# A change to a kernel

A Trainium2 kernel in raw Bass. Each change is traced through the code before it is run; then its result is given, and at the end why.

## The kernel

This version passes the check below. Parts that the changes do not touch are left out, as marked.

~~~python
import numpy as np
from contextlib import ExitStack
import concourse.bass as bass
from concourse import mybir
ALU = mybir.AluOpType
ACT = mybir.ActivationFunctionType
AX_X = mybir.AxisListType.X
F32 = mybir.dt.float32
F32R = mybir.dt.float32r
BF16 = mybir.dt.bfloat16
P = 128
B, L, D = 4, 1024, 256
NT = B * L // P
CH = L // P
NS = 64
M = 154
H, DH = 16, 16
HG = 4
NG = H // HG
IT = B * NG
KEYS = L + M
KP = 1184
KT = 10
F = 1024
# ... lines 25 to 29 left out
def tensors(nc, stack):
    def sb(name, shape, dtype=F32):
        return stack.enter_context(nc.sbuf_tensor(name, shape, dtype))
    def sem(name):
        return stack.enter_context(nc.semaphore(name))
    return sb, sem
def phase_convolution(nc, m, a):
    GR = 16
    NGR = D // GR
    RING = 4
    with ExitStack() as st:
        sb, sem = tensors(nc, st)
        U = sb("x_reversed", [P, NT, D])
        Y = sb("conv_out", [P, NT, D])
        TZ = sb("toeplitz", [P, RING, GR, P])
# ... lines 45 to 85 left out
        y_mm = sem("carry_matmul_done")
# ... lines 87 to 273 left out
        sb, sem = tensors(nc, st)
# ... lines 275 to 306 left out
def phase_projections(nc, m, a):
    SLOTS = 4
    with ExitStack() as st:
        sb, sem = tensors(nc, st)
# ... lines 311 to 319 left out
        ld = sem("weights_loaded")
        wsp = sem("weights_split")
        ones = sem("ones_ready")
# ... lines 323 to 334 left out
        done = [0] * SLOTS
        before = []
        for n, (kind, mt, c0, cols) in enumerate(plan):
# ... lines 338 to 341 left out
        def _(sp):
# ... lines 343 to 345 left out
            for n, (kind, mt, c0, cols) in enumerate(plan):
                s = n % SLOTS
                sp.wait_ge(p3, n + 1)
                for hg in range(2):
                    rows = parts[64 * hg:64 * hg + 64, s, :, :]
# ... lines 351 to 362 left out
        def _(gp):
# ... lines 364 to 374 left out
        def _(act):
# ... lines 376 to 397 left out
        def _(v):
# ... lines 399 to 412 left out
        def _(pe):
            pe.wait_ge(wsp, 4)
            for n, (kind, mt, c0, cols) in enumerate(plan):
# ... lines 416 to 418 left out
                xh, xl = (ch, cl) if kind == "c" else (m.x1h, m.x1l)
                for i, (kt, wt, xt) in enumerate((kt, wt, xt) for kt in range(2)
                                                 for wt, xt in ((wh, xl), (wl, xh), (wh, xh))):
                    mm = nc.tensor.matmul(m.ps[:, n % 4, 0:cols], wt[:, kt, w0:w0 + P], xt[:, kt, c0:c0 + cols],
                                          start=(i == 0), stop=(i == 5))
                mm.then_inc(qk_mm, 1)
            for n, (b, t, rows) in enumerate(v_plan):
                if n >= 4:
                    pe.wait_ge(v_cp, n - 3)
                if t < CH:
                    xh, xl, c0 = m.x1h, m.x1l, L * b + P * t
                else:
                    xh, xl, c0 = ch, cl, M * b + P * (t - CH)
                for i, (kt, wt, xt) in enumerate((kt, wt, xt) for kt in range(2)
                                                 for wt, xt in ((wh, xl), (wl, xh), (wh, xh))):
                    mm = nc.tensor.matmul(m.ps[0:rows, 4 + n % 4, 0:D], xt[:, kt, c0:c0 + rows],
                                          wt[:, kt, 2 * D:3 * D], start=(i == 0), stop=(i == 5))
                mm.then_inc(v_mm, 1)
# ... lines 437 to 439 left out
        for kt in range(4 * (c + 1)):
# ... lines 441 to 443 left out
def max_plan():
    units = []
    for h in range(HG):
        for i in range(CH):
# ... lines 448 to 454 left out
            units += [(h, i, c, pc) for c, pc in enumerate(chunks)]
    return units
TERMS = ((0, 0), (0, 1), (1, 0), (0, 2), (2, 0), (1, 1))
TR = 16 * len(TERMS)
# ... lines 459 to 470 stand in the diff
        mxp = sb("max_partial", [P, HG * CH, 3])
        negm = sb("minus_max", [P, HG * CH])
        rst = sb("minus_max_rest", [P, HG * CH])
        M3 = sb("minus_max_parts", [P, 3, HG * CH], BF16)
        MT = sb("minus_max_rows", [3 * HG * CH, P], BF16)
        ini = sem("constants_ready")
        ld = [sem(f"step_loaded_{s}") for s in range(S)]
        mr = [sem(f"max_rows_loaded_{s}") for s in range(S)]
# ... lines 479 to 481 left out
        t_mm = sem("small_transpose_done")
        mt_rd = sem("max_rows_ready")
        mw = sem("max_rows_written")
        s_mm = sem("score_pair_done")
        e_dn = sem("exp_pair_done")
        k_dn = sem("pair_masked")
        p_dn = sem("pv_step_done")
        o_cp = sem("pv_bank_read")
        r_dn = sem("inverse_ready")
        o_rd = sem("out_ready")
        turn = sem("waits_carried")
        o_wr = [sem(f"out_written_{c}") for c in range(2)]
        steps = score_plan()
# ... lines 495 to 511 stand in the diff
                for t, (pq, pk) in enumerate(TERMS):
                    sp.dma_start(Q[s][DH * t:DH * t + DH, :, :],
                                 m.q_dram[n, :, pq, :].rearrange("(h r) l -> r h l", r=DH)).then_inc(ld[s], 16)
                    sp.dma_start(K[s][DH * t:DH * t + DH, :, 0:KEYS],
                                 m.k_dram[n, :, pk, 0:KEYS].rearrange("(h r) l -> r h l", r=DH)).then_inc(ld[s], 16)
                sp.dma_start(V[s][:, 0:KT - 1, :],
                             m.v_dram[n, 0:P * (KT - 1), :].rearrange("(t p) c -> p t c", p=P)).then_inc(ld[s], 16)
                sp.dma_start(V[s][0:M - P, KT - 1, :],
                             m.v_dram[n, P * (KT - 1):P * (KT - 1) + M - P, :]).then_inc(ld[s], 16)
            def max_rows(n, s):
                sp.wait_ge(mt_rd, n + 1)
                sp.dma_start(m.max_dram[:, :], MT[:, :]).then_inc(mw, 16)
# ... lines 524 to 562 stand in the diff
        @blk.scalar
# ... lines 564 to 586 stand in the diff
                v.memset(K[s][TR:MR, :, :], 1.0).then_inc(ini, 1)
            v.sem_inc(o_rd, 1)
            v.wait_ge(ini, 1 + S)
            def unit(n, u):
                h, i, c, pieces = units[u]
                v.wait_ge(nat, n * NU + u + 1)
                width = pieces[-1][0] + pieces[-1][2]
                j = CH * h + i
                v.tensor_reduce(mxp[:, j, c:c + 1], m.ps[:, u % 2, 0:width], AX_X, ALU.max).then_inc(red, 1)
            def maximum(n):
                v.wait_ge(red, (n + 1) * NU)
                v.tensor_reduce(negm[:, :], mxp[:, :, :], AX_X, ALU.max, negate=True).then_inc(mx, 1)
                v.wait_ge(mx, n * 5 + 1)
                v.tensor_copy(M3[:, 0, :], negm[:, :]).then_inc(mx, 1)
                v.wait_ge(mx, n * 5 + 2)
                v.tensor_tensor(rst[:, :], negm[:, :], M3[:, 0, :], ALU.subtract).then_inc(mx, 1)
                v.wait_ge(mx, n * 5 + 3)
                v.tensor_copy(M3[:, 1, :], rst[:, :]).then_inc(mx, 1)
                v.wait_ge(mx, n * 5 + 4)
                v.tensor_tensor(M3[:, 2, :], rst[:, :], M3[:, 1, :], ALU.subtract).then_inc(mx, 1)
            def max_rows(n, s, use, first=False):
                v.wait_ge(t_mm, 1 if first else n * 3)
                if not first:
# ... lines 610 to 616 stand in the diff
                v.reciprocal(rc[:, :, :], q[:, :, :, DH]).then_inc(r_dn, 1)
                v.wait_ge(r_dn, 2 * n + c + 1)
                v.wait_ge(o_wr[c], n * 16 + 16)
                v.tensor_tensor(O[:, c, :, :, :], q[:, :, :, 0:DH],
                                rc[:, :, :].unsqueeze(3).to_broadcast([P, 4, HG, DH]), ALU.mult).then_inc(o_rd, 1)
            for u in range(NU):
# ... lines 623 to 645 stand in the diff
                    pe.wait_ge(red, n * NU + u - 1)
                bank = u % 2
                for col, k0, kn, masked in pieces:
                    mm = nc.tensor.matmul(m.ps[:, bank, col:col + kn], Q[s][0:TR, h, P * i:P * i + P],
                                          K[s][0:TR, h, k0:k0 + kn], start=True, stop=not masked)
                    if masked:
                        mm = nc.tensor.matmul(m.ps[:, bank, col + kn - P:col + kn], m.ident_bf[:, :],
                                              m.mask_bf[:, :], start=False, stop=True)
                mm.then_inc(nat, 1)
            def max_rows(n, first=False):
                pe.wait_ge(mx, n * 5 + 5)
                if not first:
# ... lines 658 to 689 stand in the diff
                if si in diag:
                    pe.wait_ge(k_dn, n * 2 * len(diag) + 2 * diag.index(si) + 2)
                first = kt == 0
                last = kt == KT - 1
                if first:
                    pe.wait_ge(o_cp, 2 * n + c + 1)
                if rows < P:
# ... lines 697 to 703 stand in the diff
            pe.wait_ge(ld[0], LOADS)
# ... lines 705 to 728 stand in the diff
        sb, sem = tensors(nc, st)
        w = sb("wout", [P, 2, D])
        wh = sb("wout_high", [P, 2, D], F32R)
        wl = sb("wout_low", [P, 2, D], F32R)
# ... lines 733 to 740 left out
        ld = sem("wout_loaded")
# ... lines 742 to 758 left out
        blk = st.enter_context(nc.Block())
        @blk.sync
        def _(sp):
            sp.dma_start(w[:, :, :], a["Wout"].rearrange("(k p) n -> p k n", p=P)).then_inc(ld, 16)
            def store(g):
                sp.wait_ge(x2r, 4 * g + 4)
                sp.dma_start(m.x2_dram[512 * g:512 * g + 512, :].rearrange("(t p) d -> p t d", p=P),
                             m.x1[:, 4 * g:4 * g + 4, :]).then_inc(x_wr, 16)
                sp.wait_ge(x_cp, 2 * g + 2)
                sp.dma_start(m.x2t_dram[:, 512 * g:512 * g + 512].rearrange("(k p) t -> p k t", p=P),
                             xt[:, g % 2, :, :]).then_inc(t_wr[g % 2], 16)
# ... lines 770 to 783 left out
        def _(gp):
# ... lines 785 to 788 left out
        def _(act):
# ... lines 790 to 808 left out
        def _(v):
# ... lines 810 to 837 left out
        def _(pe):
            def in_transposes(g):
                pe.wait_ge(o_ld[g % 2], 64 * (g // 2 + 1))
                for kt in range(2):
                    if g >= 1:
                        pe.wait_ge(ol_r, 2 * g - 1 + kt)
                    for q in range(4):
                        mm = nc.tensor.transpose(
                            m.ps[:, kt, P * q:P * q + P],
                            o[:, g % 2, q, 2 * kt:2 * kt + 2, :].rearrange("p g d -> p (g d)"), m.ident[:, :])
                    mm.then_inc(tr, 1)
            def out_transposes(g):
                for kt in range(2):
# ... lines 851 to 853 left out
                    for q in range(4):
                        mm = nc.tensor.transpose(m.ps[:, 6 + kt, P * q:P * q + P],
                                                 m.x1[:, 4 * g + q, P * kt:P * kt + P], m.ident[:, :])
                    mm.then_inc(x_tr, 1)
            pe.wait_ge(wsp, 2)
            in_transposes(0)
            for g in range(NB):
                if g + 1 < NB:
                    in_transposes(g + 1)
                pe.wait_ge(ol_r, 2 * g + 2)
                for j in range(2):
                    if g >= 2:
                        pe.wait_ge(z_r, 2 * g - 3 + j)
                    for q in range(2 * j, 2 * j + 2):
                        for i, (kt, x, y) in enumerate((kt, x, y) for kt in range(2)
                                                       for x, y in ((ol, wh), (oh, wl), (oh, wh))):
                            mm = nc.tensor.matmul(m.ps[:, 2 + 2 * (g % 2) + j, D * (q % 2):D * (q % 2) + D],
                                                  x[:, g % 2, kt, P * q:P * q + P], y[:, kt, :],
                                                  start=(i == 0), stop=(i == 5))
                    mm.then_inc(pj, 1)
                if g >= 1:
                    out_transposes(g - 1)
            out_transposes(NB - 1)
def weight_stream(nc, m, st, tag, jobs, done):
    RING = 2
# ... lines 879 to 900 stand in the diff
        sb, sem = tensors(nc, st)
        w1 = [sb(f"w1_{p}", [P, 2, F], F32R) for p in ("high", "low")]
        w2 = [sb(f"w2_{p}", [P, 2, F], F32R) for p in ("high", "low")]
        h1 = [sb(f"h1_{p}", [P, 8, F], F32R) for p in ("high", "low")]
        s1 = sb("w1_scale", [P, 8])
# ... lines 906 to 908 left out
        xh = sb("x2_high", [P, 2, 512], F32R)
        xl = sb("x2_low", [P, 2, 512], F32R)
        g = sb("silu_out", [P, 2, 512])
        h = sb("gated", [P, 2, 512])
        hh = sb("gated_high", [P, 2, 8, 512], F32R)
        hl = sb("gated_low", [P, 2, 8, 512], F32R)
        y = sb("gelu_out", [P, 4, 512])
        sc = sem("scales_loaded")
        w_dn = sem("weight_rows_split")
# ... lines 918 to 921 left out
        g_r = sem("silu_ready")
        h_r = sem("gated_ready")
        hh_r = sem("gated_high_ready")
        hl_r = sem("gated_low_ready")
        y_mm = sem("hidden_tile_done")
        y_r = sem("gelu_ready")
        y_wr = [sem(f"gelu_written_{i}") for i in range(4)]
        jobs = []
# ... lines 930 to 940 stand in the diff
                    down(i * 2 + p, p)
            up(NB - 1, 1)
            down(NB - 2, 0)
            down(NB - 1, 1)
        @blk.sync
        def _(sp):
            for t, n in ((s1, "w1_s"), (s2, "w2_s"), (s3, "h1_s")):
                sp.dma_start(t[:, :], a[n]).then_inc(sc, 16)
            sp.dma_start(x[:, :, :], m.x2t_dram[:, 0:512].rearrange("(k p) t -> p k t", p=P)).then_inc(x_ld, 16)
            w_sync(sp)
            x2t = m.x2t_dram.rearrange("(k p) (b t) -> b p k t", p=P, t=512)
            with sp.Fori(1, NB) as t:
                sp.wait_ge(x_lo, t)
                sp.dma_start(x[:, :, :], x2t[t, :, :, :]).then_inc(x_ld, 16)
# ... lines 955 to 966 stand in the diff
            act.sem_inc(y_r, 4)
            for s in range(4):
                act.sem_inc(y_wr[s], 16)
            act.wait_ge(sc, 48)
            def up(t, p):
                act.wait_ge(x_ld, t * 16 + 16)
                act.wait_ge(u_mm, t * 8)
                act.activation(xh[:, :, :], x[:, :, :], ACT.Copy).then_inc(x_hi, 1)
                def high(mt):
                    act.wait_ge(h_r, t * 8 + (mt + 3))
                    act.activation(hh[:, p, mt, :], h[:, mt % 2, :], ACT.Copy).then_inc(hh_r, 1)
                for mt in range(8):
                    act.wait_ge(u_mm, t * 8 + (mt + 1))
                    act.wait_ge(h_r, t * 8 + (mt + 1))
                    act.activation(g[:, mt % 2, :], m.ps[:, 2 * (mt % 2), :], ACT.Silu,
                                   scale=s1[:, mt:mt + 1]).then_inc(g_r, 1)
                    if mt:
                        high(mt - 1)
                high(7)
            def down(t, p):
                for mt in range(8):
                    s = mt % 4
                    act.wait_ge(y_mm, t * 8 + (mt + 1))
                    act.wait_ge(y_wr[s], t * 32 + 16 * (mt // 4 + 1))
                    act.activation(y[:, s, :], m.ps[:, 4 + s, :], ACT.Gelu, scale=s3[:, mt:mt + 1]).then_inc(y_r, 1)
                    act.wait_ge(y_r, t * 8 + (mt + 5))
                    act.dma_start(hd[t, mt, :, :], y[:, s, :]).then_inc(y_wr[s], 16)
            block_loop(act, up, down)
            for s in range(4):
                act.wait_ge(y_wr[s], NB * 32 + 16)
# ... lines 997 to 1003 stand in the diff
                v.tensor_tensor(xl[:, :, :], x[:, :, :], xh[:, :, :].bitcast(F32), ALU.subtract).then_inc(x_lo, 1)
                for mt in range(8):
                    v.wait_ge(g_r, t * 8 + (mt + 1))
# ... lines 1007 to 1036 stand in the diff
        sb, sem = tensors(nc, st)
        h2 = [sb(f"h2_{p}", [P, 8, F], F32R) for p in ("high", "low")]
        w3 = [sb(f"w3_{p}", [P, 8, D], F32R) for p in ("high", "low")]
        s4 = sb("h2_scale", [P, 8])
        s5 = sb("w3_scale", [P, D])
        hs = sb("hidden_rows", [P, 4, 512])
        hh = sb("hidden_high", [P, 2, 8, 512], F32R)
        hl = sb("hidden_low", [P, 2, 8, 512], F32R)
        g = sb("gelu2_out", [P, 2, 512])
        gh = sb("gelu2_high", [P, 8, 512], F32R)
        gl = sb("gelu2_low", [P, 8, 512], F32R)
# ... lines 1048 to 1054 left out
        w_dn = sem("weight_rows_split_e")
        r_ld = [sem(f"hidden_row_loaded_{i}") for i in range(4)]
        hh_r = sem("hidden_high_ready")
        hl_r = sem("hidden_low_ready")
        y_mm = sem("hidden2_tile_done")
        g_r = sem("gelu2_ready")
        gh_r = sem("gelu2_high_ready")
        gl_r = sem("gelu2_low_ready")
        o_mm = sem("w3_block_done")
        x_ld = sem("x2_tiles_loaded")
        z_m = sem("scaled_ready")
# ... lines 1066 to 1070 left out
        o_r = sem("out_tiles_ready")
        turn = sem("waits_carried_e")
        o_wr = sem("out_written")
        jobs = []
# ... lines 1075 to 1081 stand in the diff
        blk = st.enter_context(nc.Block())
        def block_loop(eng, body):
            with eng.Fori(0, NB // 2 - 1) as i:
                for p in range(2):
                    body(i * 2 + p, p, True)
            body(NB - 2, 0, True)
            body(NB - 1, 1, False)
        @blk.sync
        def _(sp):
            sp.sem_inc(o_wr, 16)
            sp.dma_start(s4[:, :], a["h2_s"]).then_inc(sc, 16)
            sp.dma_start(s5[:, :], a["w3_s"].partition_broadcast(P)).then_inc(sc, 16)
            def rows(t):
                for k in range(8):
                    sp.wait_ge(hl_r, t * 8 + (k + 1))
                    sp.dma_start(hs[:, k % 4, :], hd[t, k, :, :]).then_inc(r_ld[k % 4], 16)
            rows(0)
            w_sync(sp)
            def body(t, p, more):
                sp.wait_ge(z_a, t + 1)
                sp.dma_start(x2[:, :, :], x2d[t, :, :, :]).then_inc(x_ld, 16)
                if more:
                    rows(t + 1)
                sp.wait_ge(o_r, t * 4 + 4)
                sp.dma_start(od[t, :, :, :], z[:, :, :]).then_inc(o_wr, 16)
            block_loop(sp, body)
            sp.wait_ge(o_wr, 16 * NB + 16)
        @blk.gpsimd
# ... lines 1110 to 1116 stand in the diff
                    gp.tensor_tensor(gl[:, mt, :], g[:, mt % 2, :], gh[:, mt, :].bitcast(F32),
                                     ALU.subtract).then_inc(gl_r, 1)
                gp.wait_ge(x_ld, t * 16 + 16)
                gp.wait_ge(z_m, t * 4 + 8)
                gp.tensor_tensor(z[:, :, :], z[:, :, :], x2[:, :, :], ALU.add).then_inc(z_a, 1)
            block_loop(gp, body)
        @blk.scalar
        def _(act):
            act.sem_inc(g_r, 4)
            def high(t, p, k):
                act.wait_ge(r_ld[k % 4], t * 32 + 16 * (k // 4 + 1))
                act.activation(hh[:, p, k, :], hs[:, k % 4, :], ACT.Copy).then_inc(hh_r, 1)
            for k in range(8):
                high(0, 0, k)
            act.wait_ge(sc, 32)
            def body(t, p, more):
                for mt in range(8):
                    act.wait_ge(y_mm, t * 8 + (mt + 1))
                    act.wait_ge(gl_r, t * 8 + (mt + 1))
                    act.activation(g[:, mt % 2, :], m.ps[:, mt % 4, :], ACT.Gelu, scale=s4[:, mt:mt + 1]).then_inc(g_r, 1)
                    if more:
                        high(t + 1, 1 - p, mt)
                act.wait_ge(ba, t * 4 + 4)
                act.activation(sd[:, :], mv[:, :, 1], ACT.Sqrt, bias=m.eps[:, 0:1]).then_inc(sq, 1)
            block_loop(act, body)
        @blk.vector
        def _(v):
            v.sem_inc(hl_r, 4)
            v.sem_inc(z_m, 4)
            def low(t, p, k):
                v.wait_ge(hh_r, t * 8 + (k + 1))
                v.tensor_tensor(hl[:, p, k, :], hs[:, k % 4, :], hh[:, p, k, :].bitcast(F32),
# ... lines 1149 to 1155 stand in the diff
                    v.wait_ge(g_r, t * 8 + (mt + 5))
                    v.tensor_copy(gh[:, mt, :], g[:, mt % 2, :]).then_inc(gh_r, 1)
                    if more:
                        low(t + 1, 1 - p, mt)
                v.wait_ge(o_mm, t + 1)
                v.wait_ge(o_wr, t * 16 + 16)
                for q in range(4):
                    v.tensor_tensor(z[:, q, :], m.ps[:, 4 + q, 0:D], s5[:, :], ALU.mult).then_inc(z_m, 1)
# ... lines 1164 to 1167 left out
                v.sem_inc(turn, 1)
# ... lines 1169 to 1172 left out
                v.wait_ge(rr, t + 1)
                for q in range(4):
                    v.tensor_scalar(z[:, q, :], z[:, q, :], mv[:, q, 0:1], rs[:, q:q + 1], ALU.subtract,
                                    ALU.mult).then_inc(o_r, 1)
# ... lines 1177 to 1201 stand in the diff
        def sb(name, shape, dtype=F32):
            return st.enter_context(nc.sbuf_tensor(name, shape, dtype))
        m.ps = st.enter_context(nc.psum_tensor("psum", [P, 8, 512], F32))
        m.ident = sb("ident", [P, P])
# ... lines 1206 to 1209 left out
        m.q_dram = nc.dram_tensor("q_scratch", [IT, HG * DH, 3, L], BF16).ap()
        m.k_dram = nc.dram_tensor("k_scratch", [IT, HG * DH, 3, KP], BF16).ap()
        m.v_dram = nc.dram_tensor("v_scratch", [IT, KT * P, HG * 32], F32).ap()
        m.o_dram = nc.dram_tensor("o_scratch", [IT, 2, P, 4, HG * DH], F32).ap()
# ... lines 1214 to 1217 left out
        with ExitStack() as st1:
# ... lines 1219 to 1221 left out
            with ExitStack() as st2:
                m.x1h = st2.enter_context(nc.sbuf_tensor("x1t_high", [P, 2, B * L], F32R))
                m.x1l = st2.enter_context(nc.sbuf_tensor("x1t_low", [P, 2, B * L], F32R))
# ... lines 1225 to 1268 left out
~~~

## The check

Each version is built for the chip and then run in the instruction-level simulator with its race detector on. The run must end, and the outputs must be finite and agree with the reference within bounds. A version can fail by a data race, a semaphore race, a deadlock, NaN or inf, wrong values, a read of memory that it has not written, or a refusal by the build. The simulator fills memory that was never written with NaN and refuses most reads of bytes that still belong to an earlier tile. The race detector takes semaphore waits and drains, with what follows from them, as order. Queue order serves between TensorE's matmuls and transposes, except in the row-tile case below; on another engine it does not order a compute instruction's write after an earlier compute instruction's read, whatever the distance. It also counts as data races, when nothing orders them, two engines on one PSUM bank and 32-partition quadrant, reads included; two matmuls from different row tiles of one tiling mode into one bank and quadrant; and two Pool instructions in which different Q7 cores both read or both write the same 16 partitions, the cores being counted from each operand's start partition. A wait on an engine's compute instruction covers its earlier compute instructions. Most reads of SBUF or PSUM bytes last written under another tensor's name are refused, padding included.

## Change 1, to the kernel above

~~~diff
--- before.py
+++ after.py
@@ -459,12 +459,16 @@
 MR = TR + 3
 def phase_attention(nc, m, a):
     S = 3
+    RP = 8
+    AHEAD = 2
+    ROT = 6
+    UPS = 4
     with ExitStack() as st:
         sb, sem = tensors(nc, st)
         Q = [sb(f"q_rows_{s}", [MR, HG, L], BF16) for s in range(S)]
         K = [sb(f"k_rows_{s}", [MR, HG, KP], BF16) for s in range(S)]
         V = [sb(f"v_rows_{s}", [P, KT, HG * 32]) for s in range(S)]
-        PR = sb("probabilities", [P, 4, 2, 512])
+        PR = sb("probabilities", [P, RP, 2, 512])
         OT = sb("out_transposed", [P, 2, 512])
         O = sb("out_heads", [P, 2, 4, HG, DH])
         rc = sb("denominator_inverse", [P, 4, HG])
@@ -495,17 +499,21 @@
         units = max_plan()
         NU, NSP = len(units), len(steps)
         NSC = 2 * NSP
-        MAXED = 14
+        assert NU == UPS * NSP
+        MAXED = NSP - ROT
         LOADS = 16 * 14
         diag = [si for si, (c, kt, rows, off) in enumerate(steps) if kt < CH and kt >= 4 * c]
-        def unit_range(si):
-            return range(NU * si // MAXED, NU * (si + 1) // MAXED) if si < MAXED else range(0)
+        def units_at(si, more, more2):
+            ahead, u = (1, UPS * (si + ROT)) if si < MAXED else (2, UPS * (si - MAXED))
+            return [(ahead, u + k) for k in range(UPS)] if (more if ahead == 1 else more2) else []
         blk = st.enter_context(nc.Block())
         def loop(eng, body):
-            with eng.Fori(0, (IT - 1) // S) as i:
-                for s in range(S):
-                    body(i * S + s, s, i, True)
-            body(IT - 1, (IT - 1) % S, (IT - 1) // S, False)
+            body(0, 0, 0, True, True, True)
+            with eng.Fori(0, (IT - 4) // S) as i:
+                for j in range(S):
+                    body(i * S + (j + 1), (j + 1) % S, i + (j + 1) // S, False, True, True)
+            for n in range(IT - 3, IT):
+                body(n, n % S, n // S, False, n < IT - 1, n < IT - 2)
         @blk.sync
         def _(sp):
             def load(n, s):
@@ -524,39 +532,39 @@
                 sp.wait_ge(mw, n * 16 + 16)
                 sp.dma_start(Q[s][TR:MR, :, :].rearrange("o h l -> o (h l)"),
                              m.max_dram.rearrange("(o k) p -> o (k p)", o=3)).then_inc(mr[s], 16)
-            def step(n, s, i, more, load_more):
-                if load_more:
-                    sp.wait_ge(p_dn, n * NSP + 2)
+            def store(n, c):
+                sp.wait_ge(o_rd, 2 * n + (c + 2))
+                sp.dma_start(m.o_dram[n, c, :, :, :],
+                             O[:, c, :, :, :].rearrange("p q h d -> p q (h d)")).then_inc(o_wr[c], 16)
+            def body(n, s, use, first, more, more2):
+                if more2:
+                    sp.wait_ge(p_dn, n * NSP + 4)
                     load(n + 2, (s + 2) % S)
-                for c in range(2):
-                    sp.wait_ge(o_rd, 2 * n + c + 2)
-                    sp.dma_start(m.o_dram[n, c, :, :, :],
-                                 O[:, c, :, :, :].rearrange("p q h d -> p q (h d)")).then_inc(o_wr[c], 16)
-                    if c == 0 and more:
-                        max_rows(n + 1, (s + 1) % S)
+                if not first:
+                    store(n - 1, 1)
+                store(n, 0)
+                if more:
+                    max_rows(n + 1, (s + 1) % S)
             for c in range(2):
                 sp.sem_inc(o_wr[c], 16)
             load(0, 0)
             load(1, 1)
             max_rows(0, 0)
-            with sp.Fori(0, 4) as i:
-                for s in range(S):
-                    step(i * S + s, s, i, True, True)
-            for n in range(12, IT):
-                step(n, n % S, n // S, n < IT - 1, n < IT - 2)
+            loop(sp, body)
+            store(IT - 1, 1)
             for c in range(2):
                 sp.wait_ge(o_wr[c], 16 * IT + 16)
         @blk.gpsimd
         def _(gp):
             gp.memset(mxp[:, :, :], LOWEST).then_inc(ini, 1)
-            def body(n, s, i, more):
+            def body(n, s, use, first, more, more2):
                 for d, si in enumerate(diag):
                     c, kt, rows, off = steps[si]
                     for pr in range(2):
                         u = 2 * si + pr
                         gp.wait_ge(e_dn, n * NSC + u + 3)
                         gp.sem_inc(turn, 1)
-                        blk_ = PR[:, u % 4, :, off:off + P]
+                        blk_ = PR[:, u % RP, :, off:off + P]
                         gp.affine_select(out=blk_, in_=blk_, compare_op=ALU.is_ge, fill=0.0, base=0,
                                          pattern=[[0, 2], [1, P]], channel_multiplier=-1).then_inc(k_dn, 1)
             loop(gp, body)
@@ -564,23 +572,25 @@
         def _(act):
             act.sem_inc(e_dn, 2)
             act.sem_inc(o_cp, 1)
-            def body(n, s, i, more):
-                def out_copy(c):
-                    act.wait_ge(p_dn, n * NSP + (6 if c == 0 else NSP) + 2)
-                    act.wait_ge(t_mm, 3 * n + 1 + c)
-                    act.activation(OT[:, c, :], m.ps[:, 6, :], ACT.Copy).then_inc(o_cp, 1)
+            def out_copy(n, c):
+                act.wait_ge(p_dn, n * NSP + ((6 if c == 0 else NSP) + 4))
+                act.wait_ge(t_mm, n * 3 + (c + 1))
+                act.activation(OT[:, c, :], m.ps[:, 6, :], ACT.Copy).then_inc(o_cp, 1)
+            def body(n, s, use, first, more, more2):
                 for si, (c, kt, rows, off) in enumerate(steps):
                     for pr in range(2):
                         u = 2 * si + pr
-                        act.wait_ge(s_mm, n * NSC + u + 1)
-                        act.wait_ge(p_dn, n * NSP + si + 1)
+                        act.wait_ge(s_mm, n * NSC + (u + 1))
+                        act.wait_ge(p_dn, n * NSP + (si + 1))
                         b0 = 2 + 2 * (u % 2)
-                        act.activation(PR[0:rows, u % 4, :, off:512], m.ps[0:rows, b0:b0 + 2, off:512],
+                        act.activation(PR[0:rows, u % RP, :, off:512], m.ps[0:rows, b0:b0 + 2, off:512],
                                        ACT.Exp).then_inc(e_dn, 1)
-                    if si == 6:
-                        out_copy(0)
-                out_copy(1)
+                        if pr == 0 and si == 5 + AHEAD:
+                            out_copy(n, 0)
+                        if pr == 0 and si == AHEAD - 1 and not first:
+                            out_copy(n - 1, 1)
             loop(act, body)
+            out_copy(IT - 1, 1)
         @blk.vector
         def _(v):
             for s in range(S):
@@ -610,7 +620,7 @@
                     ps_, pu = (s - 1) % S, use if s else use - 1
                     v.wait_ge(mr[ps_], (pu + 1) * 16)
                 v.tensor_copy(MT[:, :], m.ps[0:3 * HG * CH, 7, 0:P // 2].bitcast(BF16)).then_inc(mt_rd, 1)
-            def normalise(n, c, more):
+            def normalise(n, c, more=True):
                 v.wait_ge(t_mm, n * 3 + (2 if c == 0 else 4 if more else 3))
                 q = m.ps[:, 7, :].rearrange("p (q h e) -> p q h e", q=4, h=HG)
                 v.wait_ge(o_rd, 2 * n + c + 1)
@@ -623,23 +633,25 @@
                 unit(0, u)
             maximum(0)
             max_rows(0, 0, 0, first=True)
-            def body(n, s, i, more):
+            for u in range(UPS * ROT):
+                unit(1, u)
+            def body(n, s, use, first, more, more2):
                 for si in range(NSP):
-                    if more:
-                        for u in unit_range(si):
-                            unit(n + 1, u)
-                        if si == MAXED - 1:
-                            maximum(n + 1)
-                        if si == MAXED:
-                            s1 = (s + 1) % S
-                            max_rows(n + 1, s1, i + (1 if s == S - 1 else 0))
+                    for ahead, u in units_at(si, more, more2):
+                        unit(n + ahead, u)
+                    if si == 2 and not first:
+                        normalise(n - 1, 1)
                     if si == 8:
-                        normalise(n, 0, more)
-                normalise(n, 1, more)
+                        normalise(n, 0)
+                    if si == MAXED - 1 and more:
+                        maximum(n + 1)
+                    if si == MAXED and more:
+                        max_rows(n + 1, (s + 1) % S, use + (s + 1) // S)
             loop(v, body)
+            normalise(IT - 1, 1, more=False)
         @blk.tensor
         def _(pe):
-            pe.sem_inc(p_dn, 2)
+            pe.sem_inc(p_dn, 4)
             def unit(n, u, s, first=False):
                 h, i, c, pieces = units[u]
                 if not first or u >= 2:
@@ -658,32 +670,31 @@
                     pe.wait_ge(o_rd, 2 * n)
                 nc.tensor.transpose(m.ps[0:3 * HG * CH, 7, 0:P // 2].bitcast(BF16),
                                     M3[:, :, :].rearrange("p a b -> p (a b)"), m.ident_bf[:, :]).then_inc(t_mm, 1)
-            def out_rows(n, c, more):
-                pe.wait_ge(o_cp, 2 * n + c + 2)
+            def out_rows(n, c, last=False):
+                pe.wait_ge(o_cp, 2 * n + (c + 2))
                 if c == 0:
                     pe.wait_ge(mt_rd, n + 1)
                     pe.wait_ge(o_rd, 2 * n + 1)
-                elif more:
+                elif last:
+                    pe.wait_ge(o_rd, 2 * n + 2)
+                else:
                     pe.wait_ge(mt_rd, n + 2)
-                else:
-                    pe.wait_ge(o_rd, 2 * n + 2)
                 for q in range(4):
                     mm = nc.tensor.transpose(m.ps[:, 7, P * q:P * q + P], OT[:, c, P * q:P * q + P], m.ident[:, :])
                 mm.then_inc(t_mm, 1)
-            def scores(n, si, s, use):
+            def scores(n, si, s, use, pr):
                 c, kt, rows, off = steps[si]
-                if si == 0:
-                    pe.wait_ge(mr[s], (use + 1) * 16)
-                for pr in range(2):
-                    u = 2 * si + pr
-                    pe.wait_ge(e_dn, n * NSC + u + 1)
-                    b0 = 2 + 2 * (u % 2)
-                    for j in range(2):
-                        mm = nc.tensor.matmul(m.ps[0:rows, b0 + j, off:512],
-                                              K[s][:, 2 * pr + j, P * kt:P * kt + rows],
-                                              Q[s][:, 2 * pr + j, 512 * c + off:512 * c + 512],
-                                              start=True, stop=True)
-                    mm.then_inc(s_mm, 1)
+                if si == 0 and pr == 0:
+                    pe.wait_ge(mr[s], use * 16 + 16)
+                u = 2 * si + pr
+                pe.wait_ge(e_dn, n * NSC + (u + 1))
+                b0 = 2 + 2 * (u % 2)
+                for j in range(2):
+                    mm = nc.tensor.matmul(m.ps[0:rows, b0 + j, off:512],
+                                          K[s][:, 2 * pr + j, P * kt:P * kt + rows],
+                                          Q[s][:, 2 * pr + j, 512 * c + off:512 * c + 512],
+                                          start=True, stop=True)
+                mm.then_inc(s_mm, 1)
             def pv(n, si, s):
                 c, kt, rows, off = steps[si]
                 pe.wait_ge(e_dn, n * NSC + 2 * si + 4)
@@ -697,7 +708,7 @@
                     pe.sem_inc(turn, 1)
                 for h in range(HG):
                     mm = nc.tensor.matmul(m.ps[32 * h:32 * h + 32, 6, off:512], V[s][0:rows, kt, 32 * h:32 * h + 32],
-                                          PR[0:rows, (2 * si + h // 2) % 4, h % 2, off:512],
+                                          PR[0:rows, (2 * si + h // 2) % RP, h % 2, off:512],
                                           start=first, stop=last, tile_position=(0, 32 * h))
                 mm.then_inc(p_dn, 1)
             pe.wait_ge(ini, 1 + S)
@@ -705,24 +716,37 @@
             for u in range(NU):
                 unit(0, u, 0, first=True)
             max_rows(0, first=True)
-            def body(n, s, i, more):
-                s1 = (s + 1) % S
-                if more:
-                    pe.wait_ge(ld[s1], (i + 1 + (1 if s == S - 1 else 0)) * LOADS)
+            pe.wait_ge(ld[1], LOADS)
+            for u in range(UPS * ROT):
+                unit(1, u, 1)
+            for si in range(AHEAD):
+                for pr in range(2):
+                    scores(0, si, 0, 0, pr)
+            def body(n, s, use, first, more, more2):
+                def scores_ahead(si, pr):
+                    if si + AHEAD < NSP:
+                        scores(n, si + AHEAD, s, use, pr)
+                    elif more:
+                        scores(n + 1, si + AHEAD - NSP, (s + 1) % S, use + (s + 1) // S, pr)
                 for si in range(NSP):
-                    scores(n, si, s, i)
-                    if more:
-                        for u in unit_range(si):
-                            unit(n + 1, u, s1)
-                        if si == MAXED:
-                            max_rows(n + 1)
-                    if si:
-                        pv(n, si - 1, s)
+                    todo = units_at(si, more, more2)
+                    if si == MAXED and more2:
+                        pe.wait_ge(ld[(s + 2) % S], (use + (s + 2) // S) * LOADS + LOADS)
+                    scores_ahead(si, 0)
+                    for ahead, u in todo[:UPS // 2]:
+                        unit(n + ahead, u, (s + ahead) % S)
+                    scores_ahead(si, 1)
+                    pv(n, si, s)
+                    for ahead, u in todo[UPS // 2:]:
+                        unit(n + ahead, u, (s + ahead) % S)
+                    if si == 2 and not first:
+                        out_rows(n - 1, 1)
                     if si == 8:
-                        out_rows(n, 0, more)
-                pv(n, NSP - 1, s)
-                out_rows(n, 1, more)
+                        out_rows(n, 0)
+                    if si == MAXED and more:
+                        max_rows(n + 1)
             loop(pe, body)
+            out_rows(IT - 1, 1, last=True)
 def phase_output(nc, m, a):
     NB = NT // 4
     with ExitStack() as st:
@@ -879,22 +903,55 @@
     sb, sem = tensors(nc, st)
     width = jobs[0][0].shape[1]
     stage = sb(f"weight_stage_{tag}", [P, RING, width])
+    low_max = sb(f"low_max_{tag}", [P, len(jobs)])
+    low_any = sb(f"low_any_{tag}", [P, 1])
+    ones = sb(f"ones_{tag}", [P, 1])
+    needed = sb(f"low_needed_{tag}", [1, 1], mybir.dt.int32)
     s_ld = [sem(f"weight_rows_loaded_{tag}_{i}") for i in range(RING)]
     s_hi = sem(f"weight_high_ready_{tag}")
+    s_fl = sem(f"low_max_chain_{tag}")
+    s_sum = sem(f"low_sum_done_{tag}")
+    s_nd = sem(f"low_needed_ready_{tag}")
     def sync(sp):
         for n, (rows, hi, lo) in enumerate(jobs):
             if n >= RING:
                 sp.wait_ge(done, n - RING + 1)
             sp.dma_start(stage[:, n % RING, 0:rows.shape[1]], rows).then_inc(s_ld[n % RING], 16)
-    def vector(v):
-        for n, (rows, hi, lo) in enumerate(jobs):
+    def low_maximum(v, n):
+        v.wait_ge(done, n + 1)
+        v.tensor_reduce(low_max[:, n:n + 1], jobs[n][2].bitcast(F32), AX_X, ALU.max,
+                        apply_absolute_value=True).then_inc(s_fl, 1)
+    def vector(v, first, last):
+        if first == 0:
+            v.memset(ones[:, :], 1.0).then_inc(s_fl, 1)
+        for n in range(first, last):
+            rows, hi, lo = jobs[n]
             v.wait_ge(s_ld[n % RING], 16 * (n // RING + 1))
             v.tensor_copy(hi, stage[:, n % RING, 0:rows.shape[1]]).then_inc(s_hi, 1)
-    def gpsimd(gp):
-        for n, (rows, hi, lo) in enumerate(jobs):
+            if n:
+                low_maximum(v, n - 1)
+        if last == len(jobs):
+            low_maximum(v, last - 1)
+            v.wait_ge(s_fl, len(jobs) + 1)
+            v.tensor_reduce(low_any[:, :], low_max[:, :], AX_X, ALU.max).then_inc(s_fl, 1)
+            v.wait_ge(s_fl, len(jobs) + 2)
+            v.tensor_scalar(low_any[:, :], low_any[:, :], 0.0, None, ALU.is_gt).then_inc(s_fl, 1)
+    def vector_needed(v):
+        v.wait_ge(s_sum, 1)
+        v.tensor_copy(needed[:, :], m.ps[0:1, 7, 0:1]).then_inc(s_nd, 1)
+    def gpsimd(gp, first, last):
+        for n in range(first, last):
+            rows, hi, lo = jobs[n]
             gp.wait_ge(s_hi, n + 1)
             gp.tensor_tensor(lo, stage[:, n % RING, 0:rows.shape[1]], hi.bitcast(F32), ALU.subtract).then_inc(done, 1)
-    return sync, vector, gpsimd
+    def low_needed(pe):
+        pe.wait_ge(s_fl, len(jobs) + 3)
+        nc.tensor.matmul(m.ps[0:1, 7, 0:1], low_any[:, :], ones[:, :], start=True, stop=True).then_inc(s_sum, 1)
+        pe.wait_ge(s_nd, 1)
+        return pe.value_load(needed[0:1, 0:1], min_val=0, max_val=P)
+    return sync, vector, vector_needed, gpsimd, low_needed
+def passes(kts, high, low, with_low):
+    return [(kt, wi, xx) for kt in kts for wi, xx in ((0, low),) + (((1, high),) if with_low else ()) + ((0, high),)]
 def phase_ffn_first(nc, m, a):
     NB = 8
     with ExitStack() as st:
@@ -930,11 +987,13 @@
         for name, w in (("w1_T", w1), ("w2_T", w2), ("h1_T", h1)):
             for k in range(a[name].shape[0] // P):
                 jobs.append((a[name][P * k:P * k + P, :], w[0][:, k, :], w[1][:, k, :]))
-        w_sync, w_vec, w_pool = weight_stream(nc, m, st, "a", jobs, w_dn)
+        w_sync, w_vec, w_flag, w_pool, low_needed = weight_stream(nc, m, st, "a", jobs, w_dn)
         hd = m.h_dram.rearrange("(k p) (b t) -> b k p t", p=P, t=512)
         blk = st.enter_context(nc.Block())
-        def block_loop(eng, up, down):
+        def block_loop(eng, up, down, after_first=None):
             up(0, 0)
+            if after_first:
+                after_first(eng)
             with eng.Fori(0, NB // 2 - 1) as i:
                 for p in range(2):
                     up(i * 2 + (p + 1), (p + 1) % 2)
@@ -955,12 +1014,14 @@
         @blk.gpsimd
         def _(gp):
             gp.sem_inc(hl_r, 2)
-            w_pool(gp)
+            w_pool(gp, 0, 4)
             def up(t, p):
                 for mt in range(8):
                     gp.wait_ge(hh_r, t * 8 + (mt + 1))
                     gp.tensor_tensor(hl[:, p, mt, :], h[:, mt % 2, :], hh[:, p, mt, :].bitcast(F32),
                                      ALU.subtract).then_inc(hl_r, 1)
+                    if isinstance(t, int) and t == 0:
+                        w_pool(gp, 4 + mt, 5 + mt)
             block_loop(gp, up, lambda t, p: None)
         @blk.scalar
         def _(act):
@@ -997,7 +1058,7 @@
         @blk.vector
         def _(v):
             v.sem_inc(h_r, 2)
-            w_vec(v)
+            w_vec(v, 0, 4)
             v.wait_ge(sc, 48)
             def up(t, p):
                 v.wait_ge(x_hi, t + 1)
@@ -1007,30 +1068,45 @@
                     v.wait_ge(hl_r, t * 8 + (mt + 1))
                     v.scalar_tensor_tensor(h[:, mt % 2, :], m.ps[:, 2 * (mt % 2) + 1, :], s2[:, mt:mt + 1],
                                            g[:, mt % 2, :], ALU.mult, ALU.mult).then_inc(h_r, 1)
-            block_loop(v, up, lambda t, p: None)
+                    if isinstance(t, int) and t == 0:
+                        w_vec(v, 4 + mt, 5 + mt)
+            block_loop(v, up, lambda t, p: None, w_flag)
         @blk.tensor
         def _(pe):
-            def up(t, p):
+            def up(t, p, with_low):
                 pe.wait_ge(x_lo, t + 1)
                 for mt in range(8):
                     pe.wait_ge(h_r, t * 8 + (mt + 1))
+                    todo = passes(range(2), xh, xl, with_low)
                     for j, w in enumerate((w1, w2)):
-                        for i, (kt, wi, xx) in enumerate((kt, wi, xx) for kt in range(2)
-                                                         for wi, xx in ((0, xl), (1, xh), (0, xh))):
+                        for i, (kt, wi, xx) in enumerate(todo):
                             mm = nc.tensor.matmul(m.ps[:, 2 * (mt % 2) + j, :], w[wi][:, kt, P * mt:P * mt + P],
-                                                  xx[:, kt, :], start=(i == 0), stop=(i == 5))
+                                                  xx[:, kt, :], start=(i == 0), stop=(i == len(todo) - 1))
                     mm.then_inc(u_mm, 1)
-            def down(t, p):
+            def down(t, p, with_low):
                 pe.wait_ge(hl_r, t * 8 + 10)
+                todo = passes(range(8), hh, hl, with_low)
                 for mt in range(8):
                     pe.wait_ge(y_r, t * 8 + (mt + 1))
-                    for i, (kt, wi, xx) in enumerate((kt, wi, xx) for kt in range(8)
-                                                     for wi, xx in ((0, hl), (1, hh), (0, hh))):
+                    for i, (kt, wi, xx) in enumerate(todo):
                         mm = nc.tensor.matmul(m.ps[:, 4 + mt % 4, :], h1[wi][:, kt, P * mt:P * mt + P],
-                                              xx[:, p, kt, :], start=(i == 0), stop=(i == 23))
+                                              xx[:, p, kt, :], start=(i == 0), stop=(i == len(todo) - 1))
                     mm.then_inc(y_mm, 1)
-            pe.wait_ge(w_dn, len(jobs))
-            block_loop(pe, up, down)
+            def later(with_low):
+                with pe.Fori(0, NB // 2 - 1) as i:
+                    for p in range(2):
+                        up(i * 2 + (p + 1), (p + 1) % 2, with_low)
+                        down(i * 2 + p, p, with_low)
+                up(NB - 1, 1, with_low)
+                down(NB - 2, 0, with_low)
+                down(NB - 1, 1, with_low)
+            pe.wait_ge(w_dn, 4)
+            up(0, 0, True)
+            needed = low_needed(pe)
+            with pe.If(needed > 0):
+                later(True)
+            with pe.Else():
+                later(False)
 def phase_ffn_second(nc, m, a, out):
     NB = 8
     with ExitStack() as st:
@@ -1075,7 +1151,7 @@
         for name, w in (("h2_T", h2), ("w3_T", w3)):
             for k in range(8):
                 jobs.append((a[name][P * k:P * k + P, :], w[0][:, k, :], w[1][:, k, :]))
-        w_sync, w_vec, w_pool = weight_stream(nc, m, st, "b", jobs, w_dn)
+        w_sync, w_vec, w_flag, w_pool, low_needed = weight_stream(nc, m, st, "b", jobs, w_dn)
         hd = m.h_dram.rearrange("(k p) (b t) -> b k p t", p=P, t=512)
         x2d = m.x2_dram.rearrange("(b t p) d -> b p t d", p=P, t=4)
         od = out.rearrange("(b t p) d -> b p t d", p=P, t=4)
@@ -1110,7 +1186,7 @@
         def _(gp):
             gp.sem_inc(gl_r, 2)
             gp.sem_inc(z_a, 1)
-            w_pool(gp)
+            w_pool(gp, 0, len(jobs))
             def body(t, p, more):
                 for mt in range(8):
                     gp.wait_ge(gh_r, t * 8 + (mt + 1))
@@ -1149,7 +1225,8 @@
                                 ALU.subtract).then_inc(hl_r, 1)
             for k in range(8):
                 low(0, 0, k)
-            w_vec(v)
+            w_vec(v, 0, len(jobs))
+            w_flag(v)
             v.wait_ge(sc, 32)
             def body(t, p, more):
                 for mt in range(8):
@@ -1177,25 +1254,32 @@
             block_loop(v, body)
         @blk.tensor
         def _(pe):
-            def body(t, p, more):
-                pe.wait_ge(hl_r, t * 8 + 12)
-                for mt in range(8):
-                    pe.wait_ge(g_r, t * 8 + (mt + 1))
-                    for i, (kt, wi, xx) in enumerate((kt, wi, xx) for kt in range(8)
-                                                     for wi, xx in ((0, hl), (1, hh), (0, hh))):
-                        mm = nc.tensor.matmul(m.ps[:, mt % 4, :], h2[wi][:, kt, P * mt:P * mt + P],
-                                              xx[:, p, kt, :], start=(i == 0), stop=(i == 23))
-                    mm.then_inc(y_mm, 1)
-                pe.wait_ge(z_m, t * 4 + 4)
-                for kt in range(8):
-                    pe.wait_ge(gl_r, t * 8 + (kt + 3))
-                    for q in range(4):
-                        for i, (xx, wi) in enumerate(((gl, 0), (gh, 1), (gh, 0))):
-                            mm = nc.tensor.matmul(m.ps[:, 4 + q, 0:D], xx[:, kt, P * q:P * q + P], w3[wi][:, kt, :],
-                                                  start=(kt == 0 and i == 0), stop=(kt == 7 and i == 2))
-                mm.then_inc(o_mm, 1)
-            pe.wait_ge(w_dn, len(jobs))
-            block_loop(pe, body)
+            def blocks(with_low):
+                def body(t, p, more):
+                    pe.wait_ge(hl_r, t * 8 + 12)
+                    todo = passes(range(8), hh, hl, with_low)
+                    for mt in range(8):
+                        pe.wait_ge(g_r, t * 8 + (mt + 1))
+                        for i, (kt, wi, xx) in enumerate(todo):
+                            mm = nc.tensor.matmul(m.ps[:, mt % 4, :], h2[wi][:, kt, P * mt:P * mt + P],
+                                                  xx[:, p, kt, :], start=(i == 0), stop=(i == len(todo) - 1))
+                        mm.then_inc(y_mm, 1)
+                    pe.wait_ge(z_m, t * 4 + 4)
+                    for kt in range(8):
+                        pe.wait_ge(gl_r, t * 8 + (kt + 3))
+                        todo = passes([kt], gh, gl, with_low)
+                        for q in range(4):
+                            for i, (_, wi, xx) in enumerate(todo):
+                                mm = nc.tensor.matmul(m.ps[:, 4 + q, 0:D], xx[:, kt, P * q:P * q + P],
+                                                      w3[wi][:, kt, :], start=(kt == 0 and i == 0),
+                                                      stop=(kt == 7 and i == len(todo) - 1))
+                    mm.then_inc(o_mm, 1)
+                block_loop(pe, body)
+            needed = low_needed(pe)
+            with pe.If(needed > 0):
+                blocks(True)
+            with pe.Else():
+                blocks(False)
 def build(nc, a, out):
     m = Mem()
     with ExitStack() as st:
~~~

### Trace

1. Hunks in order.
- Attention constants: RP=8, AHEAD=2, ROT=6, UPS=4; PR grows to 8 slots.
- MAXED = NSP-ROT; `units_at` spreads units over n+1 and n+2; `loop` peels body 0.
- SP: load waits `p_dn` +4; stores reordered, max_rows last. Pool and ACT: PR slot u%RP, `out_copy` delayed.
- DVE: normalise(n-1,1) at si 2, maximum at si 9, max_rows at si 10.
- PE: `p_dn` starts at 4, scores run two steps ahead, `out_rows` moves (bank 7).
- weight_stream: low_max, low_any, ones, needed, three semaphores, a flag matmul in bank 7, `value_load`.
- FFN one: job splitting and a PE If/Else. FFN two: the same branch, no splitting.

2. Unit counts. Row i has 128(i+1)+154 keys: 282, 410, 538, 666, 794, 922, 1050, 1178, so 1+1+2+2+2+2+3+3=16 chunks over 4 heads, NU=64. Steps: 6 for c=0, 10 for c=1, NSP=16, so the assert holds and MAXED=10. Steps si 0..9 give units 24..63 of n+1; 10..15 give 0..23 of n+2; the prologue gives 0..23 of item 1. Nothing is dropped or doubled.

3. Does `loop` index correctly? Body 0, then i 0..3, j 0..2 gives n=1..12, with s=(j+1)%3 and use=i+(j+1)//3, equal to n//3. Then 13, 14, 15, with more2 true at 13 only. The last load is item 15. Correct.

4. PR reuse. Exp (n,si) waits `p_dn >= n*16+si+1`; less the initial 4, that is pv through global step n*16+si-4. Slot u%8 was last read by step si-4. Exact. Mask writes are included, because that pv waited on `k_dn`. Score banks 2..5: `e_dn >= n*32+u+1` with 2 initial means exp u-2 has read. Across items, u=0 of n+1 waits on exp (n,30), the same banks 2,3.

5. Can the lookahead deadlock with bank 6? pv(n,0) needs `o_cp >= 2n+1`, i.e. out_copy(n-1,1), issued by ACT after exp u=2. That exp needs scores(n,1,0), issued in body n-1 at si=15, and p_dn through (n-1,13). The copy needs pv(n-1,15), issued before body n, and t_mm 3n-1, out_rows(n-1,0), issued at si=8 of body n-1. PE then waits in scores(n,2,1) for exp u=3, after the copy in ACT's queue; no cycle. pv(n,6) needs out_copy(n,0), placed after exp u=14; scores si=8 pr 0 waits only for exp 14, pr 1 for exp 15. The copy needs pv(n,5), already issued, and t_mm 3n+1, out_rows(n-1,1) at si=2. Closed.

6. Bank 7 and t_mm order: max_rows(0)=1, out_rows(0,0)=2, max_rows(1)=3, out_rows(0,1)=4, so out_rows(n,0)=3n+2, max_rows(n)=3n, out_rows(n,1)=3n+4, and 48=3·15+3 at the end. These match `3 if not more` in normalise and `n * 3` in DVE max_rows. PE out_rows(n-1,1) waits `mt_rd >= n+1`, the MT copy; out_rows(n,0) waits o_rd 2n+1, normalise(n-1,1); max_rows(n+1) waits o_rd 2n+2, normalise(n,0); the last waits o_rd 32, normalise(15,0). Every reader is covered.

7. Does unit(n+2) overwrite mxp while maximum(n+1) reads it? DVE waits `mx` of its own reduce before the copies, and units of n+2 follow. M3: rewriting for n+1 follows max_rows(n), which waited t_mm 3n. MT: `mr` of the previous slot is awaited, hence max_dram too.

8. Loads. load(n+2) takes item n-1's slot; p_dn n*16+4 means all pv of n-1 completed, and earlier PE reads with them. PE waits ld[(s+2)%3] for (n+2)//3+1 loads at si=10, before the first n+2 unit; item 1 is awaited in the prologue. SP order: load, store(n-1,1) (normalise at DVE si 2), store(n,0) (si 8), max_rows(n+1) (si 10), and scores(n+1,0) asks for mr at si 14. No cycle. normalise(n,c) waits o_wr[c] n*16+16, store(n-1,c), queued earlier on SP.

9. Space. Attention: Q 24576, K 28416, V 15360, PR 32768, OT 4096, O 2048 and about 1.2 KB, 108 KB; even with x1 and the x1t pair live, near 207.5 KB of about 212,800 bytes. FFN two: h2 65536, w3 16384, s4+s5 1056, hs 8192, hh+hl 65536, g 4096, gh+gl 32768, stage 8192 come to 201,760; x2 and z, if 4 KiB each, give 209,952, and ident and small tiles about 1.3 KB more. The additions are 64+12 bytes before padding. Some declarations are left out, but it fits as far as formed.

10. FFN one, interleaving. DVE at mt copies job 4+mt, then `low_maximum` of job 3+mt waits done ≥ 4+mt. Pool does that job at its mt-1, after hl(mt-1), needing hh(mt-1), which ACT issues after g(mt), needing h(mt-1); PE needs h_r mt+1. At mt=0 job 3 comes from the first four. At mt=7 low_maximum(11) waits done 12: Pool needs hh(7), from h(7), already written by DVE, and s_hi 12, already given. No cycle. SP's weight loads need only `done`; x for t=1 comes later and nothing in up(0) needs it.

11. The flag. s_fl: memset 1, twelve maxima 13, reduce 14, compare 15; PE waits 12+3. FFN two: 1+16=17, 18, 19=16+3. low_max is fully written, ones is under the same wait, and in-place low_any has its wait. The matmul is [128,1] by [128,1] fp32 into bank 7 with start=True; DVE reads after s_sum, PE loads after s_nd, so the DVE read precedes PE's next bank 7 write. The copy makes an int32 between 0 and 128. DVE may read PSUM; the Trainium skill's PSUM page permits it, any dtype.

12. Does removing `pe.wait_ge(w_dn, len(jobs))` expose h1, h2 or w3? s_fl 15 or 19 follows DVE's wait on the final `done`, so both Pool lows and DVE highs are ordered before PE. up(0) reads only w1, w2, under w_dn ≥ 4.

13. Are the branches equal in semaphores? Both run later/blocks with the same waits and increments; only `passes` drops the (1, high) product, and stop follows len(todo)-1. When every low is zero that product is zero, so values hold; a nonzero low takes the full branch. For w3, start is kt 0, i 0 and stop kt 7, last i.

14. Are `pe.value_load`, `pe.If`, `pe.Else` and `apply_absolute_value` accepted? The Trainium skill does not say; no line shows a refusal, so this remains the doubt.

15. Forecast: no race, cycle or miscount found. The riskiest new access is the low_needed matmul in bank 7 with DVE's read, closed by `pe.wait_ge(s_nd, 1)`. A pass is expected, with a residual risk of a builder refusal.

Verdict before the run: it passes the check (chance of passing: 80 in 100).

### Result

The version passed the check.

## Why change 1 passed

A near version deadlocked:

~~~text
DeadlockException: Deadlock detected!
simulate(): machine quiescent with 14 timeline(s) still parked — deadlock:
  Core 0: PE waits for DVE, DVE waits for PE.
  The program has branches, so an instruction said to be still to come may never run.
  Core 0: PE is stuck at I-11049 (EventSemaphore, just before kernel.py:1072): x2_low_ready (Sem196) is 0 and must be >= 1. DVE I-10891 (TensorTensor, kernel.py:1056) would add 1, but comes 2 instructions after I-10888, where DVE is stuck; 3 more instructions 
~~~

From that version to this one (the hunks that bear on the fault; 5 others are left out):

~~~diff
--- before.py
+++ after.py
@@ -918,24 +918,29 @@
                 sp.wait_ge(done, n - RING + 1)
             sp.dma_start(stage[:, n % RING, 0:rows.shape[1]], rows).then_inc(s_ld[n % RING], 16)
-    def vector(v):
-        def low_maximum(n):
-            v.wait_ge(done, n + 1)
-            v.tensor_reduce(low_max[:, n:n + 1], jobs[n][2].bitcast(F32), AX_X, ALU.max,
-                            apply_absolute_value=True).then_inc(s_fl, 1)
-        v.memset(ones[:, :], 1.0).then_inc(s_fl, 1)
-        for n, (rows, hi, lo) in enumerate(jobs):
+    def low_maximum(v, n):
+        v.wait_ge(done, n + 1)
+        v.tensor_reduce(low_max[:, n:n + 1], jobs[n][2].bitcast(F32), AX_X, ALU.max,
+                        apply_absolute_value=True).then_inc(s_fl, 1)
+    def vector(v, first, last):
+        if first == 0:
+            v.memset(ones[:, :], 1.0).then_inc(s_fl, 1)
+        for n in range(first, last):
+            rows, hi, lo = jobs[n]
             v.wait_ge(s_ld[n % RING], 16 * (n // RING + 1))
             v.tensor_copy(hi, stage[:, n % RING, 0:rows.shape[1]]).then_inc(s_hi, 1)
             if n:
-                low_maximum(n - 1)
-        low_maximum(len(jobs) - 1)
-        v.wait_ge(s_fl, len(jobs) + 1)
-        v.tensor_reduce(low_any[:, :], low_max[:, :], AX_X, ALU.max).then_inc(s_fl, 1)
-        v.wait_ge(s_fl, len(jobs) + 2)
-        v.tensor_scalar(low_any[:, :], low_any[:, :], 0.0, None, ALU.is_gt).then_inc(s_fl, 1)
+                low_maximum(v, n - 1)
+        if last == len(jobs):
+            low_maximum(v, last - 1)
+            v.wait_ge(s_fl, len(jobs) + 1)
+            v.tensor_reduce(low_any[:, :], low_max[:, :], AX_X, ALU.max).then_inc(s_fl, 1)
+            v.wait_ge(s_fl, len(jobs) + 2)
+            v.tensor_scalar(low_any[:, :], low_any[:, :], 0.0, None, ALU.is_gt).then_inc(s_fl, 1)
+    def vector_needed(v):
         v.wait_ge(s_sum, 1)
         v.tensor_copy(needed[:, :], m.ps[0:1, 7, 0:1]).then_inc(s_nd, 1)
-    def gpsimd(gp):
-        for n, (rows, hi, lo) in enumerate(jobs):
+    def gpsimd(gp, first, last):
+        for n in range(first, last):
+            rows, hi, lo = jobs[n]
             gp.wait_ge(s_hi, n + 1)
             gp.tensor_tensor(lo, stage[:, n % RING, 0:rows.shape[1]], hi.bitcast(F32), ALU.subtract).then_inc(done, 1)
@@ -945,5 +950,5 @@
         pe.wait_ge(s_nd, 1)
         return pe.value_load(needed[0:1, 0:1], min_val=0, max_val=P)
-    return sync, vector, gpsimd, low_needed
+    return sync, vector, vector_needed, gpsimd, low_needed
 def passes(kts, high, low, with_low):
     return [(kt, wi, xx) for kt in kts for wi, xx in ((0, low),) + (((1, high),) if with_low else ()) + ((0, high),)]
@@ -983,9 +988,11 @@
             for k in range(a[name].shape[0] // P):
                 jobs.append((a[name][P * k:P * k + P, :], w[0][:, k, :], w[1][:, k, :]))
-        w_sync, w_vec, w_pool, low_needed = weight_stream(nc, m, st, "a", jobs, w_dn)
+        w_sync, w_vec, w_flag, w_pool, low_needed = weight_stream(nc, m, st, "a", jobs, w_dn)
         hd = m.h_dram.rearrange("(k p) (b t) -> b k p t", p=P, t=512)
         blk = st.enter_context(nc.Block())
-        def block_loop(eng, up, down):
+        def block_loop(eng, up, down, after_first=None):
             up(0, 0)
+            if after_first:
+                after_first(eng)
             with eng.Fori(0, NB // 2 - 1) as i:
                 for p in range(2):
@@ -1050,5 +1059,5 @@
         def _(v):
             v.sem_inc(h_r, 2)
-            w_vec(v)
+            w_vec(v, 0, 4)
             v.wait_ge(sc, 48)
             def up(t, p):
@@ -1060,5 +1069,7 @@
                     v.scalar_tensor_tensor(h[:, mt % 2, :], m.ps[:, 2 * (mt % 2) + 1, :], s2[:, mt:mt + 1],
                                            g[:, mt % 2, :], ALU.mult, ALU.mult).then_inc(h_r, 1)
-            block_loop(v, up, lambda t, p: None)
+                    if isinstance(t, int) and t == 0:
+                        w_vec(v, 4 + mt, 5 + mt)
+            block_loop(v, up, lambda t, p: None, w_flag)
         @blk.tensor
         def _(pe):
~~~

The easiest place to break is where DVE answers PE's flag matmul in the first FFN phase. PE runs `up(0, 0, True)` before `needed = low_needed(pe)`, so `s_sum` rises only after that `up`. That `up` begins with `pe.wait_ge(x_lo, t + 1)`, and only DVE's own `up(0, 0)` raises `x_lo`. DVE must therefore not wait for `s_sum` before its first `up`.

In the near version `vector` ended with `v.wait_ge(s_sum, 1)` and ran whole, as `w_vec(v)`, before DVE's `up`. The message shows PE needing `x2_low_ready` to be at least 1, with DVE's I-10891 still behind I-10888, "where DVE is stuck". The message does not name the semaphore at I-10888, but it says that DVE waits for PE, and of the waits printed for DVE up to its first `x_lo` increment only `s_sum` is raised by PE.

This version moves that wait into `vector_needed` and passes it as `w_flag` to `block_loop`, where `after_first(eng)` runs after `up(0, 0)`. `w_vec(v, 0, 4)` covers the four w1 and w2 jobs that PE's `up(0)` needs; the eight h1 jobs follow inside `up`, one per `mt`, and Pool is split the same way. In the second FFN phase PE calls `low_needed(pe)` before any block, so `w_flag(v)` may precede DVE's body there. The rule, that two engines each waiting first for the other never move, comes from the code's order and the message.

On a chip. No chip run of this version is shown, and a pass in the simulator leaves that open.

The trace in hindsight. The forecast was right. Step 10 came nearest to deciding the case: it traced the split jobs through DVE, Pool, ACT and PE and found no cycle, with job 11's `done` of 12 reachable at mt=7. The trace did not test the one place the near version broke: that DVE's `s_sum` wait sits after its `up(0, 0)`. Step 11 gave only the order of matmul, copy and load, so the pass rests partly on an unexamined placement. Step 14's doubt about `value_load`, `If`, `Else` and `apply_absolute_value` is settled for the build and simulator. Step 9 assumed sizes for left-out tensors, and step 2 assumed chunk counts that left-out lines of `max_plan` decide; the assert on `NU` agrees with the latter.

To carry over. When an engine gains a wait for a value that another engine produces after its first block of work, check that the waiting engine has already issued what that first block needs; here the `s_sum` wait had to follow DVE's `up(0, 0)`.
